# A change to a kernel

A Trainium2 kernel in raw Bass. Each change is traced through the code before it is run; then its result is given, and at the end why.

## The inputs

From the reference program:

~~~python
kernel_name = 'mk_gnn_resnorm_d2_gnn_r32_e9f945'
~~~

The reference program's inputs, by name, type and shape:

~~~text
x: float32 [3125, 128]
src: int32 [100000]
dst: int32 [100000]
edge_attr_16: float32 [100000, 16]
edge_weight: float32 [100000]
node_vec1: float32 [3125, 1]
L0_gnn_w_enc: float32 [128, 128]
L0_gnn_b_enc: float32 [128]
L0_gnn_g_enc: float32 [128]
L0_gnn_be_enc: float32 [128]
L0_gnn_w_time: float32 [32, 1]
L0_gnn_b_time: float32 [32]
L0_gnn_g_time: float32 [32]
L0_gnn_be_time: float32 [32]
L0_gnn_wm: float32 [2, 160, 320]
L0_gnn_bm: float32 [2, 160]
L0_gnn_gm: float32 [2, 160]
L0_gnn_bem: float32 [2, 160]
L0_gnn_wu: float32 [2, 160, 320]
L0_gnn_bu: float32 [2, 160]
L0_gnn_gu: float32 [2, 160]
L0_gnn_beu: float32 [2, 160]
L0_gnn_wg: float32 [2, 1, 160]
L0_gnn_bg: float32 [2, 1]
L0_gnn_w_out: float32 [128, 160]
L0_gnn_b_out: float32 [128]
L1_gnn_Wl: float32 [3, 128, 128]
L1_gnn_bl: float32 [3, 128]
L1_gnn_Wr: float32 [3, 128, 128]
L1_gnn_br: float32 [3, 128]
L1_gnn_We: float32 [3, 16, 128]
L1_gnn_att_w: float32 [3, 4, 32]
L1_gnn_bias: float32 [3, 128]
L1_gnn_gamma: float32 [3, 128]
L1_gnn_beta: float32 [3, 128]
L1_gnn_Wf: float32 [128, 128]
L1_gnn_bf: float32 [128]
~~~

## The kernel

This version passes the check below. Parts that the changes do not touch are left out, as marked.

~~~python
from contextlib import ExitStack
import concourse.bass as bass
from concourse import mybir
F32 = mybir.dt.float32
BF16 = mybir.dt.bfloat16
I32 = mybir.dt.int32
ALU = mybir.AluOpType
ACT = mybir.ActivationFunctionType
AX = mybir.AxisListType
N = 3125
E = 100000
B = 112
NB = 28
NP = B * NB
LASTB = N - (NB - 1) * B
C = 782
# ... lines 17 to 21 left out
GW = 4 * HW
# ... lines 23 to 52 left out
CH = 7
KD = 56
PART = 132
# ... lines 56 to 66 left out
for _, lo, hi in SG:
    TILES.append(TILES[-1] + hi - lo)
LOADS = [(lo, min(lo + 16, hi)) for _, a, hi in PARTS for lo in range(a, hi, 16)]
# ... lines 70 to 73 left out
    def wait_ge(self, sem, value):
        if value > self.seen.get(sem.name, 0):
            self.eng.wait_ge(sem, value)
            self.seen[sem.name] = value
    def wait_own(self):
        self.wait_ge(*self.last)
    def done(self, inst, sem=None):
        sem = sem or self.own
        inst.then_inc(sem, 1)
        self.count[sem.name] = self.count.get(sem.name, 0) + 1
        self.last = (sem, self.count[sem.name])
        return self.last
def gnn_program(nc, a, out):
    with ExitStack() as ctx:
# ... lines 88 to 104 left out
        AR = sb("AR", [128, AREA])
        PS = [ctx.enter_context(nc.psum_tensor(f"PS{i}", [128, 512], F32)) for i in range(8)]
# ... lines 107 to 112 left out
        X = carve(NB * 128, B).rearrange("p (b f) -> p b f", f=128)
# ... lines 114 to 116 left out
        Z = Zf.rearrange("p (b f) -> p b f", f=161)
        z0 = cur[0]
# ... lines 119 to 138 left out
        BLb = carve(GW, B)
        BRb = carve(GW, B)
        BPQ = BLb[0:1, :]
# ... lines 142 to 147 left out
        ssq33, tw33, n33 = (carve(NB, B) for _ in range(3))
        mud = carve(2)
# ... lines 150 to 193 left out
        one_row = ones[0:1, 0:B]
# ... lines 195 to 243 left out
        SQ = tab_flat[0:B, 0:NB * D].rearrange("p (b f) -> p b f", f=D)
        SQ128 = SQ[:, :, 0:128]
        TABQ = tab_flat.rearrange("p (b f) -> p b f", f=D)
        ACC1 = acc_flat.rearrange("p (b f) -> p b f", f=162)
        trow = AR[0:2, z0:z0 + NP]
# ... lines 249 to 263 left out
        Z128 = Z[:, :, 0:128]
# ... lines 265 to 272 left out
        WL = WPQ1[:, 0:128]
        BL = BPQ[:, 0:128]
        WRx = WU1[:, 0:GW]
        den = Zf[:, NB * 128:NB * 132].rearrange("p (b h) -> p b h", h=4)
        XT = AR[:, xq0:xq0 + NB * B]
# ... lines 278 to 281 left out
        def row(v1):
            return v1.unsqueeze(0)
        def bc(v1, n):
            return v1.unsqueeze(0).to_broadcast([n, v1.shape[0]])
        def over(v2):
            return v2.unsqueeze(1).to_broadcast([B, CH, v2.shape[1]])
        def each(v2, lo, w):
            return v2[:, lo:lo + CH].unsqueeze(2).to_broadcast([B, CH, w])
        def bcF(v2):
            return v2.unsqueeze(1).to_broadcast([B, NB, v2.shape[1]])
# ... lines 292 to 294 left out
        s_w = [sem(f"s_w{i}") for i in range(14)]
# ... lines 296 to 303 left out
        s_o = sem("s_o")
        s_vown, s_sown, s_pown = sem("s_vown"), sem("s_sown"), sem("s_pown")
        s_dve, s_act, s_pe = sem("s_dve"), sem("s_act"), sem("s_pe")
        s_tp, s_ts, s_mm, s_aev, s_dev = (sem(n) for n in ("s_tp", "s_ts", "s_mm", "s_aev", "s_dev"))
# ... lines 308 to 318 left out
        s_px, s_oh2, s_scat2, s_acc2, s_rs = (sem(n) for n in ("s_px", "s_oh2", "s_scat2", "s_acc2", "s_rs"))
        s_cnt, s_lk, s_k4, s_kx, s_mk = (sem(n) for n in ("s_cnt", "s_lk", "s_k4", "s_kx", "s_mk"))
        s_ms = [sem(f"s_ms{i}") for i in range(2)]
        s_ml = [sem(f"s_ml{i}") for i in range(2)]
        def places(names):
            return {n: i + 1 for i, n in enumerate(names.split())}
        DV = places("eps identb padea keys neg dl hs cnt sb ge bt ht1 tinit xinit wenc sumsq0 sumsq1 henc "
                    "w0 wf0 wu0 src tw0 w1 us0_0 h0_0 us0_1 h0_1 us0_2 h0_2 us0_3 h0_3 "
# ... lines 327 to 336 stand in the diff
        TURNS = [7 if p in ("gat0", "gat1", "gat2", "fin") else NB for p in PH]
        def tp_at(p, b):
            return sum(TURNS[:PH.index(p)]) + b + 1 if b >= 0 else 0
        def own_at(l, b):
            return 2 * NB * l + b + 1 if b >= 0 else 0
        def upd_at(l, b):
            return 2 * NB * l + NB + b + 1 if b >= 0 else 0
        def sum_at(l, b):
# ... lines 345 to 352 stand in the diff
            per = DE.count(p)
            return NB * DE.index(p) + b * per + s + 1 if b >= 0 else 0
        def quad_at(layer, j):
            return layer * NQ + j + 1 if j >= 0 else 0
        def pair_at(layer, u):
            return layer * 2 * NQ + u + 1 if u >= 0 else 0
        def own_pair(layer, b):
            return 2 * next(j for j, x in OWN[layer].items() if x == b) + 2 if b >= 0 else -1
# ... lines 361 to 375 left out
        def half(g8):
            return min(8, T - 8 * g8)
# ... lines 378 to 387 left out
        def load_of(c):
            return next(i for i, (lo, hi) in enumerate(LOADS) if lo <= c < hi)
# ... lines 390 to 400 left out
        def gpsimd_program(e):
            w = Turn(e, s_pool)
            done = w.done
            def mile(inst, name):
                _, n = w.done(inst)
                assert n == PL[name], (n, name)
# ... lines 407 to 436 left out
            w.wait_ge(s_act, AC["rec1"])
            w.wait_ge(s_ld[3], 16 * 28)
            for n, c in enumerate(ORDER):
                if n == NPAD:
                    w.wait_ge(s_act, AC["rec0"])
# ... lines 442 to 469 left out
        def sync_program(e):
            w = Turn(e, s_o)
            def load(i, dst, src):
                e.dma_start(dst, src).then_inc(s_w[i], 16)
# ... lines 474 to 485 left out
            for i, c0 in enumerate(range(0, C, 128)):
# ... lines 487 to 492 left out
            for i, (c0, c1) in enumerate(LOADS):
                if i >= 2:
                    w.wait_ge(s_ot, groups_up_to(i - 2))
                for h in range(2):
                    e.dma_start(BC[h * KD:(h + 1) * KD, i % 2, 0:(c1 - c0) * 128],
                                key_d[h, c0:c1, :].rearrange("c p -> (c p)").unsqueeze(0).to_broadcast(
# ... lines 499 to 503 left out
            load(0, X[:, 0:NB - 1, :], a["x"][0:(NB - 1) * B, :].rearrange("(b p) f -> p b f", p=B))
            load(0, X[0:LASTB, NB - 1, :], a["x"][(NB - 1) * B:N, :])
            load(0, trow[0:1, 0:N], a["tvec"].unsqueeze(0))
            load(0, WE, a["w_encT"])
            load(0, BE, row(a["b_enc"]))
            load(0, WT[0:1, :], row(a["w_timeT"]))
            load(0, WT[1:2, :], row(a["b_time"]))
            load(0, guB[:, 0:128], bc(a["g_enc"], B))
            load(0, guB[:, 128:D], bc(a["g_time"], B))
            load(0, beuB[:, 0:128], bc(a["be_enc"], B))
            load(0, beuB[:, 128:D], bc(a["be_time"], B))
            def message_weights(l):
# ... lines 516 to 520 left out
                load(i, WPQ2[32:33, 0:D], row(a["bm"][l]))
                load(i, gB, bc(a["gm"][l], 128))
            for l in range(2):
# ... lines 524 to 526 left out
                for lo in range(0, NB, CH):
                    w.wait_ge(s_aev, aev_at(f"tab{l}", lo + CH - 1))
# ... lines 529 to 531 left out
                load(i, nbeB, bc(a["bem"][l], 128))
                load(i, BEC1[:, 32:33], a["bem"][l, 0:128].unsqueeze(1))
                load(i, BEC2[:, 32:33], a["bem"][l, 128:D].unsqueeze(1))
                load(i, GC[:, 0:1], a["gm"][l, 0:128].unsqueeze(1))
                load(i, GC[0:32, 1:2], a["gm"][l, 128:D].unsqueeze(1))
                load(i, guB, bc(a["gu"][l], B))
                load(i, beuB, bc(a["beu"][l], B))
# ... lines 539 to 542 left out
                load(i, WU1v[:, 0, D:161], a["wg"][l, 0:128].unsqueeze(1))
                load(i, WU2v[0:32, 0, D:161], a["wg"][l, 128:D].unsqueeze(1))
                load(i, WU2v[32:33, 0, 0:D], row(a["bu"][l]))
                load(i, WU2v[32:33, 0, D:161], a["bg"][l:l + 1, :])
                if l == 0:
# ... lines 548 to 550 left out
                    for g8 in range(NG + 3):
                        if g8 < NG:
                            if g8 == 0:
                                w.wait_ge(s_dve, DV["tw0"])
                            if g8 == 8:
                                w.wait_ge(s_mm, mm_at("taq0", NB - 1))
                                w.wait_ge(s_dve, DV["wu0"])
                                message_weights(1)
                            w.wait_ge(s_ea, 2 * g8 - 6)
                            e.dma_start(RG[:, g8 % 4, 0:half(g8), :].rearrange("p t w -> p (t w)"),
                                        recv[:, g8 * 8 * RW:(g8 * 8 + half(g8)) * RW]).then_inc(s_rg[g8 % 4], 16)
                        o8 = g8 - 3
# ... lines 563 to 565 left out
                else:
# ... lines 567 to 569 left out
                    for g8 in range(NG + 10):
                        if g8 < NG:
                            read_ste(e, w, 1, g8)
                        if g8 == 8:
                            w.wait_ge(s_mm, mm_at("taq1", NB - 1))
                            load(5, WO1, a["w_outT"][0:128, :])
                            load(5, WO2[0:32, :], a["w_outT"][128:D, :])
                            load(5, WO2[32:33, :], row(a["b_out"]))
                        if 2 <= g8 < NG + 2:
                            o8 = g8 - 2
# ... lines 580 to 583 left out
                        for c in range(NCH):
                            if g8 == (4 * c + 11) // 2:
                                w.wait_ge(s_mk, c + 1)
                                e.dma_start(mask_d[c], MKS[:, c % 2, :]).then_inc(s_ms[c % 2], 16)
                                e.dma_start(mrow_d[c].unsqueeze(0), MRS[:, c % 2, :]).then_inc(s_ms[c % 2], 16)
            w.wait_ge(s_mm, mm_at("out", NB - 1))
            w.wait_ge(s_dve, DV["h1_3"])
            for l in range(3):
# ... lines 592 to 596 left out
                load(i, heads(BLb), bc(a["bl"][l], B).rearrange("p (h c) -> p h c", h=4))
                load(i, heads(BRb), bc(a["br"][l], B).rearrange("p (h c) -> p h c", h=4))
# ... lines 599 to 606 left out
                load(i, heads(attB), bc(a["att"][l], 128).rearrange("p (h c) -> p h c", h=4))
                for g8 in range(4):
                    read_ste(e, w, l + 2, g8)
# ... lines 610 to 614 left out
                e.dma_start(TABG[B:128, :, :], WEx.unsqueeze(1).to_broadcast([16, NB + 1, GW])).then_inc(s_tab, 16)
                if l > 0:
                    w.wait_ge(s_dve, DV[f"ab{l - 1}"])
                load(i + 1, GBC[:, 0:1], a["gamma"][l].unsqueeze(1))
                load(i + 1, GBC[:, 1:2], a["beta"][l].unsqueeze(1))
                load(i + 1, GBC[:, 2:3], a["bias"][l].unsqueeze(1))
                for lo in range(0, NB, CH):
                    w.wait_ge(s_dev, dev_at(f"gat{l}", lo + CH - 1, 1))
                    e.dma_start(tabs_d[1].rearrange("(b p) f -> p b f", p=B)[:, lo:lo + CH, :], ZG[:, lo:lo + CH, :]).then_inc(s_tab, 16)
                for g8 in range(NG + 7):
                    if 4 <= g8 < NG:
                        read_ste(e, w, l + 2, g8)
                    for c in range(2, NCH):
                        if g8 == STEPS[c - 2][4] // 2 + 5:
                            load_masks(e, w, l, c)
                    o8 = g8 - 7
                    if o8 >= 0:
                        if o8 >= 4:
                            w.wait_ge(s_oh2, quad_at(l, 2 * o8 - 7))
                        elif l > 0:
                            w.wait_ge(s_oh2, quad_at(l - 1, NQ - 1))
                        n0, hb = nb_slot(l, 2 * o8), half(o8) // 4
                        e.dma_start(NBB[:, n0:n0 + hb, :, :].rearrange("p g k n -> p (g k n)"), nbb_d[o8][:, 0:hb * 4 * B]).then_inc(
# ... lines 638 to 650 stand in the diff
            return s_ml[mask_slot(l, c)], 32 * ((l * NCH + c) // 2 + 1)
        def load_masks(e, w, l, c):
            k = l * NCH + c
            if k >= 2:
                w.wait_ge(s_arg, k - 1)
                w.wait_ge(s_r, k - 1)
            e.dma_start(MK[:, k % 2, :], mask_d[c]).then_inc(s_ml[k % 2], 16)
            e.dma_start(MR[:, k % 2, :], mrow_d[c].unsqueeze(0)).then_inc(s_ml[k % 2], 16)
        def read_ste(e, w, layer, g8):
            if layer == 1 and g8 == 0:
# ... lines 661 to 663 left out
            if layer == 1:
                w.wait_ge(s_sum, pair_at(1, 4 * (g8 - 4) + 3) if g8 >= 4 else 0)
            elif g8 < 4:
# ... lines 667 to 669 left out
            else:
                w.wait_ge(s_e, pair_at(layer - 2, 2 * (2 * (g8 - 4) + 1) + 1))
            e.dma_start(STE[:, ste_slot(layer, 8 * g8), 0:half(g8) * 128], ste_d[g8][:, 0:half(g8) * 128]).then_inc(
                ste_sem(layer, 8 * g8)[0], 16)
        def scalar_program(e):
# ... lines 675 to 684 left out
            def to_rec(h):
                return e.activation(RECv[:, h * HC:(h + 1) * HC, 3:19], EA.rearrange("p (c w) -> p c w", w=16), ACT.Copy)
# ... lines 687 to 692 left out
            for i, c0 in enumerate(range(0, C, 128)):
# ... lines 694 to 697 left out
                done(e.activation(KT[0:nc_, i % 2, :, :],
                                  PS[6 + i % 2][0:nc_, 0:128].bitcast(BF16).rearrange("p (h n) -> p h n", h=2), ACT.Copy), s_tev)
            w.wait_ge(s_ld[1], 96)
            e.activation(RECi[:, :, 0], srci, ACT.Copy)
            e.activation(RECv[:, :, 2], wraw, ACT.Copy)
            w.wait_ge(s_ld[2], 48)
            done(to_rec(1), s_act)
            w.wait_ge(s_act, AC["rec1"])
# ... lines 706 to 717 left out
            for g in range(NSG):
# ... lines 719 to 721 left out
                done(e.activation(RHS[0:KD, 0, g % 2, :], PS[3][0:KD, 0:4 * KD], ACT.Copy), s_cv)
                if g + 1 < NSG:
                    ranks(g + 1)
                if g == 16:
                    w.wait_ge(s_ld[2], 96)
                    done(to_rec(0), s_act)
            def turn_block(p, b, bank, ring1, ring2, two):
                r = b % 3
                w.wait_ge(s_tp, tp_at(p, b))
                w.wait_ge(s_mm, mm_at(p, b - 3))
                i = e.activation(ring1[:, r, :], PS[bank][:, 0:B], ACT.Copy)
                if two:
                    i = e.activation(ring2[0:32, r, :], PS[bank][0:32, 128:128 + B], ACT.Copy)
                done(i, s_ts)
            def root(x, scale, name):
                w.wait_ge(s_dve, DV[name])
                w.wait_ge(s_dve, DV["eps"])
                return e.activation(x, x, ACT.Sqrt, bias=eps[0:x.shape[0], :], scale=scale)
            w.wait_ge(s_dve, DV["ht1"])
            for b in range(NB):
                turn_block("enc", b, b % 2, HT1, HT2, False)
            done(root(ssq33, 1.0 / 128, "sumsq0"), s_act)
            done(root(tw33, 1.0 / 32, "sumsq1"), s_act)
            for l in range(2):
                if l == 0:
                    for b in range(-1, NB):
                        if b + 1 < NB:
                            turn_block("tab0", b + 1, (b + 1) % 2, HT1, HT2, True)
                        if b >= 0:
                            w.wait_ge(s_mm, mm_at("tab0", b))
                            w.wait_ge(s_dve, DV["henc"])
                            done(e.activation(Z[:, b, 0:D], PS[2 + b % 4][0:B, 0:D], ACT.Copy), s_aev)
                for b in range(NB):
                    turn_block(f"taq{l}", b, b % 2, HT1, HT2, True)
                for j in range(-2, NQ):
                    if l == 0 and j + 2 < NQ:
# ... lines 758 to 760 left out
                        done(e.activation(SQB[:, i % 6, :, B:128],
                                          RG[:, (i // 2) % 4, (i % 2) * 4:(i % 2) * 4 + 4, 3:19], ACT.Copy), s_ea)
                    if l == 0 and 0 <= j + 1 < NQ:
                        i, g8 = j + 1, (j + 1) // 2
                        w.wait_ge(s_turn, i + 1)
                        if g8 >= 4:
                            w.wait_ge(s_st[g8 % 4], 16 * (g8 // 4))
                            w.wait_ge(s_sum, pair_at(0, 4 * (g8 - 4) + 3))
                        done(e.activation(STE[:, g8 % 4, (i % 2) * 512:(i % 2) * 512 + 512], PS[6 + i % 2][:, :], ACT.Copy), s_ste_ev)
                    if 0 <= j + 1 < NQ:
# ... lines 771 to 775 left out
                        for kk in range(4):
                            t = 4 * i + kk
                            x = e.activation(SW[:, i % 4, kk, :], SQB[:, i % 6, kk, 0:B], ACT.Copy, scale=W[:, t:t + 1])
                        done(x, s_sw)
                        if l > 0:
                            g8 = i // 2
                            if g8 >= 4:
                                w.wait_ge(s_nb[g8 % 4], 16 * (g8 // 4))
                            done(e.activation(NBB[:, i % 8, :, :], SQB[:, i % 6, :, 0:B], ACT.Copy), s_nbx)
                    if l == 1 and j >= 0 and j % 4 == 0 and j // 4 < NCH:
                        c, t0 = j // 4, 4 * chunk_start(j // 4)
                        w.wait_ge(s_kx, c)
                        done(e.activation(K4.rearrange("p (h t) -> p h t", h=4),
                                          KEY[:, t0:t0 + 32].unsqueeze(1).to_broadcast([128, 4, 32]), ACT.Copy), s_k4)
                    for u in (2 * j, 2 * j + 1):
# ... lines 791 to 794 left out
                        if b is not None and u % 2 == 0:
                            w.wait_ge(s_mm, mm_at(f"taq{l}", NB - 1))
                            w.wait_ge(s_scat, pair_at(l, own_pair(l, b - 3)))
                            e.activation(HT1[:, b % 3, :], PS[u % 4][:, 320:320 + B], ACT.Copy)
                        elif b is not None:
                            done(e.activation(HT2[0:32, b % 3, :], PS[u % 4][0:32, 320:320 + B], ACT.Copy), s_tsu)
                        if u >= 8:
                            w.wait_ge(s_vt, pair_at(l, u - 8))
                        for t in (2 * u, 2 * u + 1):
                            w.wait_own()
                            done(e.activation(JK, PS[u % 4][:, (t % 2) * D:(t % 2 + 1) * D], ACT.Square,
# ... lines 806 to 808 left out
                def sums_turned(b):
                    w.wait_ge(s_tpu, sum_at(l, b))
                    w.wait_ge(s_mmu, sum_at(l, b - 3))
                    e.activation(MT1[:, b % 3, :], PS[b % 2][:, 0:B], ACT.Copy)
                    done(e.activation(MT2[:, b % 3, :], PS[b % 2][0:33, 128:128 + B], ACT.Copy), s_tsu)
                def roots(q):
                    lo = q * CH
                    done(root(ssq33[:, lo:lo + CH], 1.0 / D, f"us{l}_{q}"), s_act)
                    tc = tw33[:, lo:lo + CH]
                    done(e.activation(tc, U[:, lo:lo + CH, D], ACT.Exp, scale=-1.0), s_act)
                def norm_root(q):
                    lo = q * CH
                    w.wait_ge(s_dve, DV[f"on{q}"])
                    done(e.activation(n33[:, lo:lo + CH], n33[:, lo:lo + CH], ACT.Sqrt), s_act)
                def row_root(q):
                    lo = q * CH
                    done(root(ssq33[:, lo:lo + CH], 1.0 / 128, f"x{q}_0"), s_act)
# ... lines 826 to 835 left out
                def products_out(q, ks):
                    p, n = ("tab1", D) if l == 0 else ("out", 128)
                    w.wait_ge(s_mm, mm_at(p, q * CH + ks[-1]))
                    for k in ks:
                        done(e.activation(Z[:, q * CH + k, 0:n], PS[(2, 2, 2, 5)[q] + BANK[k]][0:B, PLACE[k] * n:(PLACE[k] + 1) * n], ACT.Copy), s_aev)
                def products(q, norm_of=None, roots_of=None):
                    for k in range(CH):
                        b = q * CH + k
                        turn_block("tab1" if l == 0 else "out", b, b % 2, HT1, HT2, True)
# ... lines 845 to 866 left out
            for l in range(3):
                p = f"gat{l}"
                if l == 0:
                    for g in range(7):
                        w.wait_ge(s_tp, tp_at(p, g))
                        done(e.activation(XT[:, g * TG:(g + 1) * TG], PS[g % 4][:, 0:TG], ACT.Copy), s_ts)
                for j in range(LASTR):
# ... lines 874 to 879 left out
                    for i in weighted_in(j):
# ... lines 881 to 883 left out
                        done(e.activation(SQ4[:, i % 4, :, :], NBB[:, nb_slot(l, i), :, :], ACT.Copy), s_oh2)
                p = ("gat1", "gat2", "fin")[l]
                w.wait_ge(s_w[7 + 2 * l], 48)
                for g in range(7):
                    n = TG if g < 6 else 3 * B + LASTB
                    w.wait_ge(s_tp, tp_at(p, g))
                    x = e.activation(XT[:, g * TG:g * TG + n], PS[g % 4][:, 0:n], ACT.Identity, bias=GBC[:, 2:3], accum_out=ST[:, g:g + 1])
                    if n < TG:
                        x = e.activation(XT[:, g * TG + n:(g + 1) * TG], PS[g % 4][:, n:TG], ACT.Identity, bias=GBC[:, 2:3])
                    done(x, s_ts)
                w.wait_ge(s_dve, DV[f"nm{l}"])
                for g in range(7):
# ... lines 896 to 898 left out
                    x = e.activation(JT[:, 0:n], XT[:, g * TG:g * TG + n], ACT.Square, bias=ST[:, 16:17], accum_out=ST[:, 8 + g:9 + g])
                    if g < 6:
                        done(x)
                done(x, s_act)
                w.wait_ge(s_dve, DV[f"vr{l}"])
                done(e.activation(ST[:, 17:18], ST[:, 17:18], ACT.Sqrt, bias=eps[:, :], scale=1.0 / N), s_act)
                w.wait_ge(s_dve, DV[f"ab{l}"])
# ... lines 906 to 917 stand in the diff
            w.wait_ge(s_dve, DV["identb"])
            w.wait_ge(s_dve, DV["keys"])
            for i, c0 in enumerate(range(0, C, 128)):
                nc_ = min(128, C - c0)
                w.wait_ge(s_tev, i - 1)
                e.transpose(PS[6 + i % 2][0:nc_, 0:64].bitcast(BF16), lob[:, c0:c0 + nc_], identb[:, :])
                done(e.transpose(PS[6 + i % 2][0:nc_, 64:128].bitcast(BF16), hib[:, c0:c0 + nc_], identb[:, :]), s_tr)
            for q in range(6):
                lo, hi = q * PART, min((q + 1) * PART, C)
                w.wait_ge(s_koh, q + 1)
                for c in range(lo, hi):
# ... lines 929 to 936 left out
            done(e.matmul(PS[3][0:KD, 0:4 * KD].rearrange("p (k n) -> p k n", k=4), ident[0:KD, 0:KD],
                          SB.unsqueeze(1).to_broadcast([KD, 4, KD]), start=True, stop=True), s_pe)
            def count(g, kk, r0, r1):
                q, c0, _ = SG[g]
                x = OH[q % 2][:, :, c0 + kk - q * PART]
                return e.matmul(PS[3][0:KD, r0 * KD:r1 * KD].rearrange("p (k n) -> p k n", n=KD), x[:, 0:KD],
                                x[:, KD:112].unsqueeze(1).to_broadcast([128, r1 - r0, KD]), start=False, stop=True, skip_group_check=True)
            def equal(g):
# ... lines 945 to 948 left out
                e.matmul(o[:, 0:nt * 128].rearrange("p (k n) -> p k n", k=nt), identb[:, :],
                         NEG.unsqueeze(1).to_broadcast([128, nt, 128]), start=True, stop=False, skip_group_check=True)
                for kk in range(nt):
                    x = OTB[:, g % 4, kk * 128:(kk + 1) * 128]
                    i = e.matmul(o[:, kk * 128:(kk + 1) * 128], x, x, start=False, stop=(kk == nt - 1), skip_group_check=True)
                done(i, s_gm)
            def look_up(g):
                w.wait_ge(s_cb, g + 1)
                for n in range(TILES[g], TILES[g + 1]):
# ... lines 958 to 961 left out
                    e.matmul(o, x, RHS[:, 0, g % 2, kk * KD:(kk + 1) * KD], start=True, stop=False, skip_group_check=True)
                    i = e.matmul(o, x, RHS[:, 1, g % 2, kk * KD:(kk + 1) * KD], start=False, stop=True, skip_group_check=True)
# ... lines 964 to 1001 left out
            w.wait_ge(s_w[0], 16 * 11)
            for b in range(-1, NB):
                if b + 1 < NB:
                    turn_block("enc", b + 1, X, (b + 1) % 2, False)
# ... lines 1006 to 1008 left out
                w.wait_ge(s_ts, tp_at("enc", b))
                w.wait_ge(s_dve, DV["wenc"])
                w.wait_ge(s_dev, dev_at("enc", b - 2))
                e.matmul(PS[bk][0:B, 0:128], HT1[:, b % 3, :], WE, start=True, stop=False)
                e.matmul(PS[bk][0:B, 0:128], one_row, BE, start=False, stop=True)
                done(e.matmul(PS[bk][0:B, 128:D], trow[:, b * B:(b + 1) * B], WT, start=True, stop=True, skip_group_check=True), s_mm)
            for l in range(2):
                for p, c0 in ((f"tab{l}", 0), (f"taq{l}", D))[l:]:
                    for b in range(-1, NB):
# ... lines 1018 to 1025 left out
                        if p == "tab0":
                            w.wait_ge(s_aev, aev_at(p, b - 4))
                        else:
                            w.wait_ge(s_aev, aev_at(f"tab{l}", NB - 1))
                            w.wait_ge(s_dev, dev_at(p, b - 4))
                        e.matmul(o, HT1[:, b % 3, :], WPQ1[:, c0:c0 + D], start=True, stop=False)
                        done(e.matmul(o, HT2z[:, b % 3, :], WPQ2z[:, c0:c0 + D], start=False, stop=True), s_mm)
                w.wait_ge(s_dve, DV[f"wf{l}"])
                w.wait_ge(s_dev, dev_at(f"taq{l}", NB - 1))
# ... lines 1035 to 1038 left out
                for j in range(-2, NQ + 2):
# ... lines 1040 to 1052 left out
                    for u in (2 * j, 2 * j + 1):
                        v_ = u - 4
                        if 0 <= v_:
# ... lines 1056 to 1058 left out
                            for t in (2 * v_, 2 * v_ + 1):
                                x = e.matmul(PS[4 + v_ % 2][0:B, (t % 2) * 161:(t % 2 + 1) * 161], SW[:, (t // 4) % 4, t % 4, :],
                                             VB[:, v_ % 6, t % 2, :], start=True, stop=True, skip_group_check=True)
                            b = OWN[l].get(v_ // 2 - 1) if v_ % 2 == 0 else None
                            if b is not None:
                                o = PS[4][0:B, 322:483]
                                w.wait_ge(s_tsu, own_at(l, b))
                                e.matmul(o, HT1[:, b % 3, :], WU1v[:, 0, :], start=True, stop=False, skip_group_check=True)
                                x = e.matmul(o, HT2z[:, b % 3, :], WU2zv[:, 0, :], start=False, stop=True, skip_group_check=True)
                            done(x, s_scat)
                        if 0 <= u < 2 * NQ:
# ... lines 1070 to 1075 left out
                            w.wait_ge(s_dev, dev_at(f"taq{l}", NB - 1))
                            w.wait_ge(s_dve, DV["bt"])
                            for t in (2 * u, 2 * u + 1):
                                o = PS[u % 4][:, (t % 2) * D:(t % 2 + 1) * D]
                                e.matmul(o, STE[0:B, ste_slot(l, t), (t % 8) * 128:(t % 8 + 1) * 128],
                                         TABQ[0:B, bass.ds(block_of(cp, "tensor", t), 1), :], start=True, stop=False, skip_group_check=True)
                                w.wait_ge(*gath_sem(l, t))
                                x = e.matmul(o, ident[:, :], XJ1[:, t % 32, :], start=False, stop=True, skip_group_check=True)
# ... lines 1084 to 1092 left out
                def updated(q, bank):
                    for k in range(-1, CH):
# ... lines 1095 to 1101 left out
                        e.matmul(o, MT1[:, b % 3, :], WU1v[:, 1, :], start=True, stop=False, skip_group_check=True)
                        done(e.matmul(o, MT2z[:, b % 3, :], WU2zv[:, 1, :], start=False, stop=True, skip_group_check=True), s_mmu)
                def products(q, bank):
                    p, n = ("tab1", D) if l == 0 else ("out", 128)
                    w.wait_ge(s_dve, DV[f"h{l}_{q}"])
                    for k in range(-1, CH):
# ... lines 1108 to 1116 left out
                        else:
                            w.wait_ge(s_w[5], 48)
                        e.matmul(o, HT1[:, b % 3, :], WPQ1[:, 0:n], start=True, stop=False, skip_group_check=True)
                        done(e.matmul(o, HT2z[:, b % 3, :], WPQ2z[:, 0:n], start=False, stop=True, skip_group_check=True), s_mm)
                p = "tab1" if l == 0 else "out"
# ... lines 1122 to 1129 left out
                w.wait_ge(s_dve, DV[f"us{l}_0"])
                products(0, 2)
                w.wait_ge(s_dve, DV[f"us{l}_1"])
                updated(2, 5)
                w.wait_ge(s_aev, aev_at(p, CH - 1))
# ... lines 1135 to 1137 left out
                w.wait_ge(s_aev, aev_at(p, 2 * CH - 1))
# ... lines 1139 to 1141 left out
            for l in range(3):
                p = f"gat{l}"
                if l == 0:
                    w.wait_ge(s_aev, aev_at("out", NB - 1))
                    turn_groups(p, X, lambda g: DV[f"x{(4 * g + 3) // CH}_1"])
                for b in range(NB):
# ... lines 1148 to 1152 left out
                    w.wait_ge(s_dev, dev_at(p, b - 4, 1))
                    e.matmul(PS[4 + b % 4][0:B, 0:GW], XT[:, b * B:(b + 1) * B], WLx, start=True, stop=True, skip_group_check=True)
                    done(e.matmul(PS[4 + b % 4][0:B, GW:2 * GW], XT[:, b * B:(b + 1) * B], WRx, start=True, stop=True, skip_group_check=True), s_mm)
                cp = {}
                def scat(v_):
# ... lines 1158 to 1161 left out
                    for t in (2 * v_, 2 * v_ + 1):
                        x = e.matmul(PS[6 + v_ % 2][0:B, (t % 2) * 132:(t % 2 + 1) * 132], SQ4[:, i % 4, t % 4, :],
                                     PX[:, i % 5, t % 4, :, :].rearrange("p h c -> p (h c)"), start=True, stop=True, skip_group_check=True)
                    done(x, s_scat2)
                for j in range(LASTR):
                    def pair(u):
                        if u >= 4:
                            w.wait_ge(s_att, pair_at(l, u - 4))
                        w.wait_ge(s_dev, dev_at(p, NB - 1, 1))
                        w.wait_ge(s_tab, 128 + 80 * (l + 1))
                        for t in (2 * u, 2 * u + 1):
                            o = PS[u % 4][:, (t % 2) * GW:(t % 2 + 1) * GW]
                            w.wait_ge(*ste_sem(l + 2, t))
                            e.matmul(o, STE[:, ste_slot(l + 2, t), (t % 8) * 128:(t % 8 + 1) * 128],
                                     TABG[:, bass.ds(block_of(cp, "tensor", t), 1), :], start=True, stop=False, skip_group_check=True)
                            w.wait_ge(*gath_sem(l + 2, t))
                            x = e.matmul(o, ident[:, :], xj2(t)[:, t % 4, :], start=False, stop=True, skip_group_check=True)
# ... lines 1179 to 1185 left out
                    if c is not None:
                        w.wait_ge(s_s0, chunk_at(l, c))
                        e.matmul(PS[5][0:1, 128:256], SS[:, 0:1], ident[:, :], start=True, stop=True, skip_group_check=True)
                        done(e.matmul(PS[5][0:1, 256:384], SS[:, 127:128], ident[:, :], start=True, stop=True, skip_group_check=True), s_v)
                    c = step_of(j, 2)
                    if c is not None:
                        w.wait_ge(s_car, chunk_at(l, c))
                        e.matmul(PS[5][:, 384:385], GL_, ones[0:1, 0:1], start=True, stop=True, skip_group_check=True)
                        done(e.matmul(PS[5][:, 385:386], GE_, ones[0:1, 0:1], start=True, stop=True, skip_group_check=True), s_c)
                    c = step_of(j, 4)
                    if c is not None:
# ... lines 1197 to 1201 left out
                        e.matmul(PS[4][0:B, 128:132], MR[:, mask_slot(l, c), 512:624], FR, start=True, stop=False, skip_group_check=True)
                        done(e.matmul(PS[4][0:B, 128:132], MR[:, mask_slot(l, c), 624:736], ones[0:1, 0:4],
                                      start=False, stop=True, skip_group_check=True), s_r)
                    vs = [2 * i + k for i in weighted_in(j - 2) for k in range(2)]
                    for v_ in vs[0:2]:
                        scat(v_)
                    if j < NQ:
                        pair(2 * j)
                    for v_ in vs[2:3]:
                        scat(v_)
                    if j < NQ:
                        pair(2 * j + 1)
# ... lines 1214 to 1226 stand in the diff
            def v(inst):
                return w.done(inst)
            def mile(inst, name):
                _, n = w.done(inst, s_dve)
                assert n == DV[name], (n, name)
            def mean_free(w3, d, width):
                w.wait_own()
                v(e.tensor_reduce(d, w3, AX.X, ALU.add))
# ... lines 1235 to 1237 left out
                v(e.tensor_tensor(w3, w3, d.unsqueeze(2).to_broadcast(list(w3.shape)), ALU.subtract))
            def sumsq(z3, sq, ssq, name):
                v(e.tensor_tensor(sq, z3, z3, ALU.mult))
                w.wait_own()
                mile(e.tensor_reduce(ssq, sq, AX.X, ALU.add), name)
            def inverse(ssq, name):
                w.wait_ge(s_act, AC[name])
                v(e.reciprocal(ssq, ssq))
                w.wait_own()
# ... lines 1247 to 1265 left out
            def onehots(n):
                q = n % 6
                lo, hi = q * PART, min((q + 1) * PART, C)
                if 2 <= n < 6:
                    w.wait_ge(s_hp, n - 1)
                elif n >= 6:
                    i = n - 6
                    w.wait_ge(s_hs, sum(1 for q_, _, _ in SG if q_ in [p_[0] for p_ in PARTS[0:i + 1]]))
                for kk in range(112):
                    x = e.tensor_scalar(OH[q % 2][:, kk, 0:hi - lo], (lob if kk < KD else hib)[:, lo:hi], float(kk % KD), None, ALU.is_equal)
# ... lines 1276 to 1309 left out
            v(e.tensor_tensor(BS, TE, NT, ALU.subtract))
# ... lines 1311 to 1336 left out
            for g in range(NSG + 5):
                if g < NSG:
                    q, c0, c1 = SG[g]
                    i = load_of(c0)
                    x0 = (c0 - LOADS[i][0]) * 128
# ... lines 1342 to 1344 left out
                    done(e.tensor_scalar(OTB[:, g % 4, 0:(c1 - c0) * 128], BC[:, i % 2, x0:x0 + (c1 - c0) * 128], iop[0:112, :], None, ALU.is_equal), s_ot)
                if 2 <= g < NSG + 2:
                    i = g - 2
                    w.wait_ge(s_cv, i + 1)
                    done(e.tensor_tensor(RHS[0:KD, 1, i % 2, :], PS[3][0:KD, 0:4 * KD], RHS[0:KD, 0, i % 2, :], ALU.subtract), s_cb)
                if g in (50, 83, 116, 149):
                    onehots(6 + (50, 83, 116, 149).index(g))
                if g >= 5:
                    for m in range(TILES[g - 5] // 8, -(-TILES[g - 4] // 8)):
                        n1 = min(8 * m + 8, C)
                        if n1 <= TILES[g - 4]:
                            w.wait_ge(s_xp, next(g_ for g_ in range(NSG) if TILES[g_ + 1] >= n1) + 1)
                            done(e.tensor_reduce(POSF[:, 8 * (m % 2):8 * (m % 2) + n1 - 8 * m],
                                                 PS[1 + m % 2][:, 0:(n1 - 8 * m) * KD].rearrange("p (k n) -> p k n", n=KD), AX.X, ALU.max), s_xr)
# ... lines 1359 to 1363 left out
            v(e.tensor_reduce(TEc, TED, AX.X, ALU.add))
# ... lines 1365 to 1375 left out
            w.wait_ge(s_act, AC["rec0"])
# ... lines 1377 to 1381 left out
            w.wait_ge(s_w[0], 16 * 11)
# ... lines 1383 to 1390 left out
            for b in range(NB):
                w.wait_ge(s_mm, mm_at("enc", b))
# ... lines 1393 to 1404 left out
            def residual_norm(lo, name, act):
                Xc, Zc, nc_ = X[:, lo:lo + CH, :], Z128[:, lo:lo + CH, :], n33[:, lo:lo + CH]
                v(e.tensor_tensor(Xc, Xc, Zc, ALU.add))
                w.wait_own()
                v(e.tensor_reduce(nc_, Xc, AX.X, ALU.add))
                w.wait_own()
                v(e.tensor_scalar(nc_, nc_, 1.0 / 128, None, ALU.mult))
                w.wait_own()
                v(e.tensor_tensor(Xc, Xc, each(n33, lo, 128), ALU.subtract))
                w.wait_own()
                sumsq(Xc, SQ128[:, lo:lo + CH, :], ssq33[:, lo:lo + CH], name + "_0")
                inverse(ssq33[:, lo:lo + CH], act)
                mile(e.tensor_tensor(Xc, Xc, each(ssq33, lo, 128), ALU.mult), name + "_1")
            def message_signs(l):
                w.wait_own()
                w.wait_ge(s_w[1 + 2 * l], 16 * 6)
# ... lines 1421 to 1435 left out
            def update(l, q):
# ... lines 1437 to 1448 left out
                w.wait_ge(s_act, AC[f"tw{l}_{q}"])
# ... lines 1450 to 1464 left out
            def rows_out(q):
# ... lines 1466 to 1468 left out
                w.wait_ge(s_aev, aev_at("out", lo + CH - 1))
# ... lines 1470 to 1472 left out
                w.wait_ge(s_act, AC[f"on{q}"])
# ... lines 1474 to 1481 left out
            for l in range(2):
                w.wait_own()
                v(e.memset(TABQ[:, NB, :], 0.0))
                for b in range(NB):
                    w.wait_ge(s_mm, mm_at(f"taq{l}", b))
                    done(e.tensor_copy(TABQ[0:B, b, :], PS[2 + b % 4][0:B, 0:D]), s_dev)
                w.wait_ge(s_w[2 + 2 * l], 16 * 15)
# ... lines 1489 to 1631 left out
            def gat_weights(l):
                w.wait_own()
                w.wait_ge(s_w[6 + 2 * l], 16 * 6)
# ... lines 1635 to 1640 left out
                for x, lo, hi, one in ((WLx, 0, 128, 0.0), (WRx, 0, 128, 0.0), (BLb, 0, B, 1.0), (BRb, 0, B, 0.0), (WEx, 0, 16, 0.0)):
                    x = x[lo:hi, :].rearrange("p (h c) -> p h c", h=4)
                    w.wait_own()
                    v(e.tensor_tensor(RL[lo:hi, 0, 0:128].rearrange("p (h c) -> p h c", h=4), x[:, :, 0:32], s3[lo:hi, :, :], ALU.mult))
                    v(e.memset(x[:, :, 32], one))
                    w.wait_own()
                    v(e.tensor_reduce(x[:, :, 33], RL[lo:hi, 0, 0:128].rearrange("p (h c) -> p h c", h=4), AX.X, ALU.add))
                    w.wait_own()
                    r = e.tensor_scalar(x[:, :, 34], x[:, :, 33], -1.0, None, ALU.mult)
                    if hi == 16:
# ... lines 1651 to 1658 left out
            def leaky(l, g):
                x = XT[:, g * TG:(g + 1) * TG]
                w.wait_ge(s_aff, 7 * l + g + 1)
                mile(e.scalar_tensor_tensor(x, x, 0.02, x, ALU.mult, ALU.max), f"hc{l}_{g}")
            gat_weights(0)
            gat_init(0)
            for l in range(3):
                p = f"gat{l}"
                for b in range(NB):
                    if l > 0 and b % 4 == 0:
                        for g in ((0, 1) if b == 0 else (b // 4 + 1,)):
                            if g < 7:
                                leaky(l - 1, g)
                    w.wait_ge(s_mm, mm_at(p, b))
                    done(e.tensor_tensor(ZG[:, b, :], PS[4 + b % 4][0:B, 0:GW], BLb, ALU.add), s_dev)
                    done(e.tensor_tensor(TABG[0:B, b, :], PS[4 + b % 4][0:B, GW:2 * GW], BRb, ALU.add), s_dev)
                cs = {}
                def add():
# ... lines 1677 to 1681 left out
                    if t == 4 * chunk_start(c):
# ... lines 1683 to 1689 left out
                        acc_done_[0] = w.done(e.tensor_tensor(
                            o, o, PS[4][0:B, 128:132].unsqueeze(1).unsqueeze(3).to_broadcast([B, 1, 4, 33]), ALU.mult), s_rs)
# ... lines 1692 to 1707 left out
                def carries(c):
# ... lines 1709 to 1735 left out
                    done(e.tensor_tensor(FD, vr[:, :, 0], NW, ALU.subtract), s_car)
                def args(c):
# ... lines 1738 to 1749 left out
                    done(e.tensor_tensor(SS, PS[5][:, 0:128], SS, ALU.subtract), s_arg)
                def weight(i):
# ... lines 1752 to 1755 left out
                    done(e.tensor_tensor(
                        PX[:, i % 5, :, :, :], xj2(4 * i).rearrange("p k (h c) -> p k h c", h=4)[:, :, :, 0:33],
                        PS[4][:, 0:128].rearrange("p (h t) -> p t h", h=4)[:, t0:t0 + 4, :].unsqueeze(3).to_broadcast([128, 4, 4, 33]),
                        ALU.mult), s_px)
                def terms(u):
# ... lines 1761 to 1764 left out
                    done(e.scalar_tensor_tensor(
                        AB[:, j % 2, kk:kk + 2, :], PS[u % 4][:, 0:2 * GW].rearrange("p (k f) -> p k f", k=2), 0.0,
                        attB.unsqueeze(1).to_broadcast([128, 2, GW]), ALU.max, ALU.mult), s_att)
                def scores(j):
                    w.wait_ge(s_att, pair_at(l, 2 * j + 1))
                    c = chunk_of(j)
                    if c >= 2:
                        w.wait_ge(s_at, chunk_at(l, c - 2))
                    t0 = 4 * (j - chunk_start(c))
                    done(e.tensor_reduce(AL[:, c % 2, :, t0:t0 + 4].rearrange("p h t -> p t h"),
# ... lines 1775 to 1781 stand in the diff
                        c = step_of(j, n)
                        if c is not None:
                            step(c)
                    add()
                    if quads:
                        weight(quads[0])
                    add()
# ... lines 1789 to 1807 left out
                for g in range(7):
                    n = slice(16 * g, 16 * g + 16)
                    mile(e.tensor_tensor(Ov[:, n, :], Av[:, n, 0:32], dv[:, n].unsqueeze(2).to_broadcast([B, 16, 32]), ALU.mult), f"ov{l}_{g}")
                w.wait_ge(s_ts, tp_at(("gat1", "gat2", "fin")[l], 6))
                v(e.tensor_reduce(ST[:, 15:16], ST[:, 0:7], AX.X, ALU.add))
                w.wait_own()
                mile(e.tensor_scalar(ST[:, 16:17], ST[:, 15:16], -1.0 / N, None, ALU.mult), f"nm{l}")
                if l < 2:
                    gat_weights(l + 1)
                    gat_init(l + 1)
                w.wait_ge(s_act, AC[f"sq{l}"])
                mile(e.tensor_reduce(ST[:, 17:18], ST[:, 8:15], AX.X, ALU.add), f"vr{l}")
                w.wait_ge(s_act, AC[f"sd{l}"])
                v(e.reciprocal(ST[:, 18:19], ST[:, 17:18]))
                w.wait_own()
# ... lines 1823 to 1834 stand in the diff
            gpsimd_program(e)
        @block.scalar
        def _(e):
            scalar_program(e)
        @block.tensor
        def _(e):
            tensor_program(e)
        @block.vector
# ... lines 1843 to 1847 left out
def arrange(inputs):
# ... lines 1849 to 1853 left out
    return {
# ... lines 1855 to 1862 left out
        "Wf": c(h("Wf")), "bf": c(h("bf")),
# ... lines 1864 to 1878 left out
~~~

## The check

Each version is built for the chip and then run in the instruction-level simulator with its race detector on. The run must end, and the outputs must be finite and agree with the reference within bounds. A version can fail by a data race, a semaphore race, a deadlock, NaN or inf, wrong values, a read of memory that it has not written, or a refusal by the build. The simulator fills memory that was never written with NaN and refuses most reads of bytes that still belong to an earlier tile.

## Change 1, to the kernel above

~~~diff
--- before.py
+++ after.py
@@ -327,10 +327,10 @@
                     "wf1 wu1 us1_0 h1_0 us1_1 h1_1 on0 x0_0 x0_1 us1_2 h1_2 on1 x1_0 x1_1 us1_3 h1_3 on2 x2_0 x2_1 on3 x3_0 x3_1 "
                     "ga0 init0 gedge0 ov0_0 ov0_1 ov0_2 ov0_3 ov0_4 ov0_5 ov0_6 nm0 ga1 init1 vr0 ab0 hc0_0 hc0_1 hc0_2 hc0_3 hc0_4 hc0_5 hc0_6 "
                     "gedge1 ov1_0 ov1_1 ov1_2 ov1_3 ov1_4 ov1_5 ov1_6 nm1 ga2 init2 vr1 ab1 hc1_0 hc1_1 hc1_2 hc1_3 hc1_4 hc1_5 hc1_6 "
-                    "gedge2 ov2_0 ov2_1 ov2_2 ov2_3 ov2_4 ov2_5 ov2_6 nm2 vr2 ab2 hc2_0 hc2_1 hc2_2 hc2_3 hc2_4 hc2_5 hc2_6 "
-                    "y0_0 y0_1 y1_0 y1_1 y2_0 y2_1 y3_0 y3_1")
+                    "wf gedge2 ov2_0 ov2_1 ov2_2 ov2_3 ov2_4 ov2_5 ov2_6 nm2 vr2 ab2 hc2_0 hc2_1 hc2_2 y0_0 hc2_3 y1_0 y0_1 "
+                    "hc2_4 y2_0 y1_1 hc2_5 y3_0 y2_1 hc2_6 y4_0 y3_1 y5_0 y4_1 y6_0 y5_1 y6_1")
         AC = places("rec1 rec0 rms0 rms1 us0_0 tw0_0 us0_1 tw0_1 us0_2 tw0_2 us0_3 tw0_3 us1_0 tw1_0 us1_1 tw1_1 "
-                    "on0 x0 us1_2 tw1_2 on1 x1 us1_3 tw1_3 on2 x2 on3 x3 sq0 sd0 sq1 sd1 sq2 sd2 y0 y1 y2 y3")
+                    "on0 x0 us1_2 tw1_2 on1 x1 us1_3 tw1_3 on2 x2 on3 x3 sq0 sd0 sq1 sd1 sq2 sd2 z0 z1 y0 z2 y1 z3 y2 z4 y3 z5 y4 z6 y5 y6")
         PM = places("tot cinit blk be0 be1")
         PL = places("ident0 ones ident iota dsti srci wraw padt0 padt1 padt lt0 lt rhs0 rhs iop pad0 pad tio onesN acc0 acc1 acc2 acc3 acc4")
         PH = ("enc", "tab0", "taq0", "tab1", "taq1", "out", "gat0", "gat1", "gat2", "fin")
@@ -345,8 +345,8 @@
             return NB * l + b + 1 if b >= 0 else 0
         def mm_at(p, b):
             return NB * PH.index(p) + b + 1 if b >= 0 else 0
-        AE = ("tab0", "tab1", "out", "fin")
-        DE = ("enc", "taq0", "taq1", "gat0", "gat0", "gat1", "gat1", "gat2", "gat2")
+        AE = ("tab0", "tab1", "out")
+        DE = ("enc", "taq0", "taq1", "gat0", "gat0", "gat1", "gat1", "gat2", "gat2", "fin")
         def aev_at(p, b):
             return NB * AE.index(p) + b + 1 if b >= 0 else 0
         def dev_at(p, b, s=0):
@@ -638,13 +638,13 @@
                             nl_sem(l, 2 * o8)[0], 16)
             w.wait_ge(s_dev, dev_at("gat2", NB - 1, 1))
             load(12, WL, a["Wf"])
-            load(12, BL[:, 0:128], row(a["bf"]))
-            for q, lo in enumerate(range(0, NB, CH)):
-                w.wait_ge(s_dve, DV[f"y{q}_1"])
-                hi = min(lo + CH, NB - 1)
+            load(12, BLb[:, 0:128], bc(a["bf"], B))
+            for g in range(7):
+                lo, hi = 4 * g, min(4 * g + 4, NB - 1)
+                w.wait_ge(s_dve, DV[f"y{g}_1"])
                 e.dma_start(out[lo * B:hi * B, :].rearrange("(b p) f -> p b f", p=B), X[:, lo:hi, :]).then_inc(s_o, 16)
             e.dma_start(out[(NB - 1) * B:N, :], X[0:LASTB, NB - 1, :]).then_inc(s_o, 16)
-            w.wait_ge(s_o, 16 * 5)
+            w.wait_ge(s_o, 16 * 8)
         def mask_slot(l, c):
             return (l * NCH + c) % 2
         def mask_sem(l, c):
@@ -906,12 +906,12 @@
                 for g in range(7):
                     done(e.activation(XT[:, g * TG:(g + 1) * TG], XT[:, g * TG:(g + 1) * TG], ACT.Identity,
                                       scale=ST[:, 18:19], bias=ST[:, 19:20]), s_aff)
-            for b in range(NB):
-                w.wait_ge(s_mm, mm_at("fin", b))
-                done(e.activation(Z128[:, b, :], PS[4 + b % 4][0:B, 0:128], ACT.Copy), s_aev)
-                if b % CH == CH - 1:
-                    q, lo = b // CH, b + 1 - CH
-                    done(root(ssq33[:, lo:lo + CH], 1.0 / 128, f"y{q}_0"), s_act)
+            for g in range(8):
+                if g < 7:
+                    w.wait_ge(s_dev, dev_at("fin", g))
+                    done(e.activation(SQ128[:, 4 * g:4 * g + 4, :], X[:, 4 * g:4 * g + 4, :], ACT.Square), s_act)
+                if g > 0:
+                    done(root(ssq33[:, 4 * g - 4:4 * g], 1.0 / 128, f"y{g - 1}_0"), s_act)
         def tensor_program(e):
             w = Turn(e, s_pown)
             done = w.done
@@ -1214,13 +1214,14 @@
                     for v_ in vs[3:]:
                         scat(v_)
                 turn_groups(("gat1", "gat2", "fin")[l], H2, lambda g: DV[f"ov{l}_{g}"])
-            for b in range(NB):
-                o = PS[4 + b % 4][0:B, 0:128]
-                w.wait_ge(s_dve, DV[f"hc2_{b // 4}"])
-                w.wait_ge(s_w[12], 32)
-                w.wait_ge(s_aev, aev_at("fin", b - 4))
-                e.matmul(o, XT[:, b * B:(b + 1) * B], WL, start=True, stop=False)
-                done(e.matmul(o, one_row, BL[:, 0:128], start=False, stop=True), s_mm)
+            for g in range(7):
+                w.wait_ge(s_dve, DV[f"hc2_{g}"])
+                w.wait_ge(s_dve, DV["wf"])
+                w.wait_ge(s_dev, dev_at("fin", g - 4))
+                for k in range(4):
+                    x = e.matmul(PS[4 + g % 4][0:B, k * 128:(k + 1) * 128], XT[:, (4 * g + k) * B:(4 * g + k + 1) * B], WL,
+                                 start=True, stop=True, skip_group_check=True)
+                done(x, s_mm)
         def vector_program(e):
             w = Turn(e, s_vown)
             done = w.done
@@ -1775,7 +1776,31 @@
                                          AB[:, j % 2, :, :].rearrange("p k (h c) -> p k h c", h=4), AX.X, ALU.add), s_lin)
                 w.wait_ge(s_pool, PL[f"acc{l + 2}"])
                 acc_done_ = [(s_vown, 0)]
+                def prepared(n):
+                    lo = n // 4 * CH
+                    w.wait_ge(s_w[12], 32)
+                    w.wait_ge(*step_done_[0])
+                    if n < 16:
+                        Xq, nq = X[:, lo:lo + CH, :], n33[:, lo:lo + CH]
+                        if n % 4 == 0:
+                            x = e.tensor_tensor(Xq, Xq, over(BLb[:, 0:128]), ALU.add)
+                        elif n % 4 == 1:
+                            x = e.tensor_reduce(nq, Xq, AX.X, ALU.add)
+                        elif n % 4 == 2:
+                            x = e.tensor_scalar(nq, nq, 1.0 / 128, None, ALU.mult)
+                        else:
+                            x = e.tensor_tensor(Xq, Xq, each(n33, lo, 128), ALU.subtract)
+                        step_done_[0] = v(x)
+                    elif n == 16:
+                        step_done_[0] = v(e.tensor_reduce(mud[:, 0:1], WL.unsqueeze(1), AX.X, ALU.add))
+                    elif n == 17:
+                        step_done_[0] = v(e.tensor_scalar(mud[:, 0:1], mud[:, 0:1], 1.0 / 128, None, ALU.mult))
+                    else:
+                        mile(e.tensor_tensor(WL, WL, mud[:, 0:1].to_broadcast([128, 128]), ALU.subtract), "wf")
+                step_done_ = [(s_vown, 0)]
                 for j in range(LASTR):
+                    if l == 2 and 40 <= j < 154 and j % 6 == 4:
+                        prepared((j - 40) // 6)
                     tiles = [4 * i + k for i in weighted_in(j - 2) for k in range(4)]
                     quads = weighted_in(j)
                     for n, step in ((0, scans), (1, carries), (2, args)):
@@ -1823,12 +1848,23 @@
                 v(e.tensor_tensor(ST[:, 18:19], ST[:, 18:19], GBC[:, 0:1], ALU.mult))
                 w.wait_own()
                 mile(e.scalar_tensor_tensor(ST[:, 19:20], ST[:, 18:19], ST[:, 16:17], GBC[:, 1:2], ALU.mult, ALU.add), f"ab{l}")
-            for g in range(7):
-                leaky(2, g)
-            for q, lo in enumerate(range(0, NB, CH)):
-                w.wait_own()
-                w.wait_ge(s_aev, aev_at("fin", lo + CH - 1))
-                residual_norm(lo, f"y{q}", f"y{q}")
+            for g in range(9):
+                for i in ((0, 1) if g == 0 else (g + 1,)):
+                    if i < 7:
+                        leaky(2, i)
+                if g < 7:
+                    Xg = X[:, 4 * g:4 * g + 4, :]
+                    w.wait_ge(s_mm, mm_at("fin", g))
+                    done(e.tensor_tensor(Xg, Xg, PS[4 + g % 4][0:B, 0:512].rearrange("p (b f) -> p b f", f=128), ALU.add), s_dev)
+                if 1 <= g < 8:
+                    lo = 4 * g - 4
+                    w.wait_ge(s_act, AC[f"z{g - 1}"])
+                    mile(e.tensor_reduce(ssq33[:, lo:lo + 4], SQ128[:, lo:lo + 4, :], AX.X, ALU.add), f"y{g - 1}_0")
+                if g >= 2:
+                    lo = 4 * g - 8
+                    Xg = X[:, lo:lo + 4, :]
+                    inverse(ssq33[:, lo:lo + 4], f"y{g - 2}")
+                    mile(e.tensor_tensor(Xg, Xg, ssq33[:, lo:lo + 4].unsqueeze(2).to_broadcast([B, 4, 128]), ALU.mult), f"y{g - 2}_1")
         block = ctx.enter_context(nc.Block())
         @block.gpsimd
         def _(e):
~~~

### Trace

1. The diff, hunk by hunk.
- Milestones: DV gains `wf` before `gedge2`, and the tail `hc2_*`/`y*` is reordered for seven groups. AC gains `z0`..`z6` and `y4`..`y6`.
- Phase lists: `fin` moves from AE to DE, so s_dev replaces s_aev for it.
- Sync: `load(12, ...)` now fills `BLb[:, 0:128]` on 112 partitions. There are seven output stores plus the remainder, and the s_o total is 16*8.
- Scalar: the PSUM copies into Z128 are gone. Square writes SQ128 per group of four blocks, and the roots run one group later.
- Tensor: seven groups of four matmuls into banks 4..7, with no bias matmul, waiting on `DV["wf"]`.
- Vector, layer loop: `prepared(n)` runs at `l == 2` inside `for j in range(LASTR)`, touching X, n33, BLb, WL and mud, with a wait on s_w[12].
- Vector, tail: nine iterations of leaky, add, reduce and multiply.

2. Counts in DE and PH. `dev_at("fin", g)` = 28*9 + g + 1, so 253..259. gat2 has index 7 and two increments per block, so it ends at 7*28 + 56 = 252; the new adds carry on at 253. `mm_at("fin", g)` = 252 + g + 1, with one `done` per group. The two sequences agree.

3. Do the tail milestones match emission order? Vector g=0 gives hc2_0, hc2_1. g=1 gives hc2_2, y0_0. g=2 gives hc2_3, y1_0, y0_1. g=5 gives hc2_6, y4_0, y3_1. g=6 gives y5_0, y4_1, g=7 gives y6_0, y5_1, and g=8 gives y6_1. That is the printed list. Scalar gives z0; z1 y0; ... z6 y5; y6, also as listed. `wf` precedes `gedge2` if `gedge2` is emitted after the j loop; that line is left out.

4. Can the tail itself lock? Vector iteration g needs mm g, which needs hc2_g, emitted an iteration earlier (0 and 1 at g=0). Scalar z_g needs the add of iteration g, and its root g-1 needs y(g-1)_0, for which vector needs only z(g-1). Vector's inverse at iteration g needs y(g-2), which scalar issues after z(g-1). No cycle appears.

5. Memory in the tail. The add publishes s_dev, Square reads X behind it, the reduce waits `AC[f"z{g - 1}"]`, and the scaling of X waits a later s_act value. Bank 4 + g%4 is reused at g=4 behind `dev_at("fin", 0)`. A group fills 4*128 fp32 = 2 KiB, one bank, and each matmul is a complete group, so a later start clearing has_written bits does no damage: the Trainium skill says first_mm clears bits, not data.

6. The arithmetic of `prepared`. X + bf is centred per row, and WL has each row's mean over its 128 outputs removed, so the sum with XT@WL is already centred. j runs 40, 46, ..., 148, giving n = 0..18: sixteen X steps and three WL steps. Each waits on the previous `step_done_`, so same-engine reads after writes are fenced as the skill's VectorE page requires. The mathematics holds.

7. Who writes s_w[12], and when? Question: are the two loads issued before vector reaches j=40? `prepared` begins with `w.wait_ge(s_w[12], 32)`, on its very first call. Its only increments are `load(12, WL, a["Wf"])` and `load(12, BLb[:, 0:128], bc(a["bf"], B))`, 16 each. These stand at twelve spaces of indentation, outside `for l in range(3):`, below the body whose last part is `for g8 in range(NG + 7):`. The sync engine therefore issues them only after every load of layer 2, including all its mask loads. Their own `w.wait_ge(s_dev, dev_at("gat2", NB - 1, 1))` is satisfied early, but it is not the first obstacle.

8. What do the layer-2 loads on sync wait for? Within that g8 loop, `for c in range(2, NCH)` calls `load_masks(e, w, l, c)`, which does `w.wait_ge(s_arg, k - 1)` with k = 2*NCH + c. s_arg is incremented by `done(e.tensor_tensor(SS, PS[5][:, 0:128], SS, ALU.subtract), s_arg)` in vector's `args(c)`, called from the same j loop through `step_of(j, n)`. E = 100000 needs at least 782 tiles of 128, so at least 196 quads. Chunks cover at most 32 tiles (`KEY[:, t0:t0 + 32]`), so NCH is at least 25. For c = 24 sync needs s_arg at 2*NCH + 23, i.e. args of chunk 22.

9. Does vector get there? At j=40 vector has scored at most quads 0..39, about five chunks, and `prepared(0)` stands at the top of the iteration, before `scans`, `carries`, `args` and `add`. Vector halts at the s_w[12] wait, so s_arg stays at most near 2*NCH + 5. Sync stops at about c = 7 or 8, well short of c = 24, and never reaches `load(12, ...)`. The `seen` cache does not skip the wait, since s_w[12] has no earlier printed wait on vector.

10. Could sync escape by another route? The index loads there wait too: `read_ste` for g8 up to NG-1 waits s_e near the last pairs, and the NBB loads wait s_oh2 up to `quad_at(l, 2 * o8 - 7)`. PE `pair(u)` waits `s_att` at `u - 4`, which vector's `terms` raises, so PE stops a few pairs past vector's. The exact s_e producer and `STEPS` are left out, but the s_arg chain alone closes the cycle. Before the change only PE, after its last edge tile, waited on s_w[12], so sync could finish first.

11. Remaining places. `mud` with two columns is enough for `mud[:, 0:1]`. BLb's last earlier readers, the ZG adds, are covered by the s_dev wait before the load. The eight stores match `16 * 8`. No further fault shows.

12. Weighing. The tail and the algebra look sound. The cycle is vector at j=40 waiting for s_w[12], sync holding that load behind mask loads, and the mask loads waiting for s_arg from vector beyond j=40. It does not depend on timing and comes before any output is produced, so the forecast is a hang.

Verdict before the run: it deadlocks (chance of passing: 4 in 100).

### Result

The version deadlocked.

~~~text
DeadlockException: Deadlock detected!
simulate(): machine quiescent with 8 timeline(s) still parked — deadlock:
  Core 0: SP waits for PE, PE waits for DVE, DVE waits for SP.
  Core 0: SP is stuck at I-179017 (DMACopy, kernel.py:672): s_e (Sem225) is 896 and must be >= 900. PE I-94907 (Matmult, kernel.py:1178) would add 1, but comes 6 instructions after I-94885, where PE is stuck; 321 more instructions would add to it.
  Core 0: PE is stuck at I-94885 (EventSemaphore, just before kernel.py:1175): s_att (Sem226) is 892 and must be >= 893. DVE I-165028 (TensorScalarPtr, kernel.py:1766) would add 1, but comes 2 instructions after I-165025, where DVE is stuck; 325 more instructions would add to it.
  Core 0: DVE is stuck at I-165025 (TensorTensor, kernel.py:1786): s_w12 (Sem125) is 0 and must be >= 32. SP I-179434 (DMACopy, kernel.py:473) would add 16, but comes 233 instructions after I-179017, where SP is stuck; 1 more instruction would add to it.
  Core 0: PL is stuck at I-14806 (EventSemaphore, just before kernel.py:468): s_e (Sem225) is 896 and must be >= 898. PE I-94907 (Matmult, kernel.py:1178) would add 1, but comes 6 instructions after I-94885, where PE is stuck; 321 more instructions would add to it.
  Core 0: ACT is stuck at I-31592 (Activation, kernel.py:884): s_scat2 (Sem240) is 860 and must be >= 862. PE I-94935 (Matmult, kernel.py:1163) would add 1, but comes 15 instructions after I-94885, where PE is stuck; 357 more instructions would add to it.
~~~

## Trying a fix

Steps 7 to 10 found this: DVE's `prepared(0)` needs `s_w12` at 32 and sees 0; step 10's `read_ste` route is where SP stops, `s_e` 896 against 900, behind PE's `s_att` 892 against 893. `load(12, ...)` must precede that `g8` loop.

~~~diff
--- before.py
+++ after.py
@@ -622,4 +622,8 @@
                     w.wait_ge(s_dev, dev_at(f"gat{l}", lo + CH - 1, 1))
                     e.dma_start(tabs_d[1].rearrange("(b p) f -> p b f", p=B)[:, lo:lo + CH, :], ZG[:, lo:lo + CH, :]).then_inc(s_tab, 16)
+                if l == 2:
+                    w.wait_ge(s_dev, dev_at("gat2", NB - 1, 1))
+                    load(12, WL, a["Wf"])
+                    load(12, BLb[:, 0:128], bc(a["bf"], B))
                 for g8 in range(NG + 7):
                     if 4 <= g8 < NG:
@@ -637,7 +641,4 @@
                         e.dma_start(NBB[:, n0:n0 + hb, :, :].rearrange("p g k n -> p (g k n)"), nbb_d[o8][:, 0:hb * 4 * B]).then_inc(
                             nl_sem(l, 2 * o8)[0], 16)
-            w.wait_ge(s_dev, dev_at("gat2", NB - 1, 1))
-            load(12, WL, a["Wf"])
-            load(12, BLb[:, 0:128], bc(a["bf"], B))
             for g in range(7):
                 lo, hi = 4 * g, min(4 * g + 4, NB - 1)
~~~

Both loads now wait only for the last `gat2` projection add, which vector finishes before its `j` loop, so `prepared(0)` can proceed and the cycle is gone. That same wait covers the last reads of `BLb` and likely of the weights under `WL`. The new risk is a left-out use of those bytes during the layer-2 loop, or a fault in the tail that never ran. The milestone asserts already passed at build, which favours a pass. Chance of passing: 86 in 100.

The patched version passed the check.

The run confirms that both loads complete early enough and that the tail, never reached before, agrees with the reference; it was not run on a chip. The patch cures the fault and keeps the whole change. The moved `w.wait_ge(s_dev, ...)` repeats the preceding loop's last wait, so it adds no order. The forecast's "wait only" is false: `w.wait_ge(s_dve, DV[f"ab{l - 1}"])` also stands ahead of the loads. The try's "must precede that `g8` loop" is too strict: sync reached the `read_ste` at which it stuck, so a place inside the loop ahead of that read would also end this cycle.

## Why change 1 failed

The rule, from the code and the message, is that a wait may not depend on an increment queued behind that wait's own consequences. Before the change only PE's tail waited for these loads, after the work that sync's loop needed from the other engines. On a chip this also hangs (not run): the Trainium skill's page on hangs lists an unsatisfiable set of semaphore waits as a cause.

The trace in hindsight. The forecast of a deadlock was right. Step 7 decided it: vector's first `prepared` call waits on loads placed after sync's layer loop. Step 12 names the wrong closing link with "the mask loads waiting for s_arg": the run shows sync stuck at the STE read in `read_ste`. The message gives 892 + 1 + 325 = 1218 increments of s_att in all, which is 6 × NQ, so NQ = 203. The awaited value is 4 × 203 + 4 × (g8 - 4) + 4, so g8 = 25. Step 9's "Sync stops at about c = 7 or 8" is a guess resting on the left-out `STEPS`, and it places the stop at a mask load, where sync did not stop. Step 10 had named the STE route and the s_att chain, but kept s_arg as the closing link; whether s_arg would have blocked later was not run. Its left-out s_e producer is settled by the message: a PE matmult in `pair(u)`. The patched version passed, which supports steps 2 to 6 on the tail and the arithmetic.

To carry over. When a new wait is added inside an engine's loop, find the queue that issues the matching load and check that everything ahead of it there can complete without that engine passing the wait. Check each ring-refill wait on that queue, since the queue blocks at the first one that cannot be met.
